# A change to a kernel

A Trainium2 kernel in raw Bass. Each change is traced through the code before it is run; then its result is given, and at the end why.

## The inputs

From the reference program:

~~~python
kernel_name = 'mk_gnn_resnorm_d2_gnn_r8_7613c3'
~~~

The reference program's inputs, by name, type and shape:

~~~text
x: float32 [12500, 32]
src: int32 [212500]
dst: int32 [212500]
edge_attr_32: float32 [212500, 32]
edge_type_86: int32 [212500]
L0_gnn_W1: float32 [96, 64]
L0_gnn_b1: float32 [64]
L0_gnn_W2: float32 [64, 32]
L0_gnn_b2: float32 [32]
L1_gnn_weight: float32 [16, 32, 32]
L1_gnn_w_comp: float32 [86, 16]
L1_gnn_self_loop_weight: float32 [32, 32]
L1_gnn_A1_w: float32 [32, 32]
L1_gnn_A1_b: float32 [32]
L1_gnn_A2_w: float32 [32, 32]
L1_gnn_A2_b: float32 [32]
L1_gnn_rel_emb: float32 [86, 32]
~~~

## The kernel

This version passes the check below. Parts that the changes do not touch are left out, as marked.

~~~python
from contextlib import ExitStack
import numpy as np
import concourse.bass as bass
from concourse import mybir
P = 128
N_NODES, N_EDGES = 12500, 212500
F = 32
HID = 64
BASES = 16
STREAMS = 4
LEN = 512
TILES = LEN // P
SLOTS = STREAMS * TILES
STEPS = -(-N_EDGES // (STREAMS * LEN))
STEPS += -STEPS % 8
STREAM = STEPS * LEN
EDGES = STREAMS * STREAM
ROW = EDGES // P
NODE_COLS = -(-N_NODES // P)
NODES = P * NODE_COLS
CHUNK = 14
CHUNKS = NODE_COLS // CHUNK
GROUPS = [(a, min(a + 4, CHUNK)) for a in range(0, CHUNK, 4)]
SHIFT = 16384
SEARCH = 11
SEARCHES = (NODE_COLS + 1) // SEARCH
EARLY_COLS = 5 * SEARCH - 1
HALVES = [(0, 1024), (1024, ROW)]
PARTS = 3
KCH = BASES // 4
BIG = 3.0e38
EPS = 1e-5
PRE = 8
C_BANK = [(2, 3, 6)[n % 3] for n in range(SLOTS - 1)] + [3]
C_FREE = [max(m for m in range(-SLOTS, n) if C_BANK[m % SLOTS] == C_BANK[n]) + 1 for n in range(SLOTS)]
G_BUFS = 8
IN_FLIGHT = 3
TURNS = ((5, 6, 8, 9), 11, 0)
LATE_TURNS = ((9, 11, 13, 14), 15, 2)
ZERO = 2 * ROW
N_ZERO = EDGES * F // (P * ZERO)
LATE = 2 * STREAMS * LEN + G_BUFS * LEN + 2 * STREAMS * LEN
LATE = max(LATE, ZERO + 3 * ROW + ROW + 1 + (NODE_COLS + 1) * P // 2)
fp32, bf16, i32 = mybir.dt.float32, mybir.dt.bfloat16, mybir.dt.int32
ALU = mybir.AluOpType
ACT = mybir.ActivationFunctionType
AX = mybir.AxisListType
def bc(ap, shape, axis):
    return ap.unsqueeze(axis).broadcast_to(shape)
class Step:
    def __init__(self, unroll, i, off):
        self.unroll, self.i, self.off = unroll, i, off
        self.known = isinstance(i, int)
        self.at = i * unroll + off
    def plus(self, n):
        return Step(self.unroll, self.i, self.off + n)
    def slot(self, n):
        return self.off % n
    def earlier(self, n):
        return self.i * (self.unroll // n) + self.off // n
    def exists(self):
        return not self.known or 0 <= self.at < STEPS
def run_steps(eng, body, unroll):
    for off in range(unroll):
        body(Step(unroll, 0, off))
    with eng.Fori(1, STEPS // unroll - 1) as i:
        for off in range(unroll):
            body(Step(unroll, i, off))
    for off in range(unroll):
        body(Step(unroll, STEPS // unroll - 1, off))
def build(nc, t):
    ctx = ExitStack()
    with ctx:
        def sb(name, shape, dt=fp32):
            return ctx.enter_context(nc.sbuf_tensor(name, shape, dt))
        def dram(name, shape, dt=fp32):
            return nc.dram_tensor(name, shape, dt, kind="Internal").ap()
        def sem(name):
            return ctx.enter_context(nc.semaphore(name))
        keep_dram = dram("keep_dram", [EDGES], bf16)
        type_dram = dram("type_dram", [EDGES], bf16)
        spread = dram("spread", [EDGES + NODES, F])
        max_rows = dram("max_rows", [EDGES, F])
        sum_rows = dram("sum_rows", [EDGES, 2 * F])
        h_dram = dram("h_dram", [NODES, 4 * F])
        y_dram = dram("y_dram", [NODES, F])
        ident = sb("ident", [P, P])
        w1 = sb("w1", [P, 3, 2, P])
        w2 = sb("w2", [P, 2, P])
        b1 = sb("b1", [P, 1])
        b2 = sb("b2", [P, F])
        a1w = sb("a1w", [P, F])
        a1b = sb("a1b", [P, 1])
# ... lines 94 to 109 left out
        early = sb("early", [P, 3 * NODE_COLS * F])
# ... lines 111 to 113 left out
        dst_i = early[:, 0:ROW].bitcast(i32)
        prev_i = early[:, ROW:2 * ROW].bitcast(i32)
        type_i = early[:, 2 * ROW:3 * ROW].bitcast(i32)
        keep_b = early[:, 3 * ROW:3 * ROW + ROW // 2].bitcast(bf16)
        type_b = early[:, 3 * ROW + ROW // 2:4 * ROW].bitcast(bf16)
        sel_f = early[:, 4 * ROW:4 * ROW + 2 * KCH * P].rearrange("p (k n) -> p k n", n=P)
        head = sb("head", [P, 1], i32)
        step_98 = sb("step_98", [P, P])
        minus_col = sb("minus_col", [P, NODE_COLS + 1])
        head_f = sb("head_f", [P, 1])
        head_col = sb("head_col", [P, NODE_COLS + 1])
        node_less = sb("node_less", [P, NODE_COLS + 1])
        rows_below = sb("rows_below", [P, NODE_COLS + 1])
# ... lines 127 to 143 left out
        node_c = sb("node_c", [P, CHUNK, F])
        stat_a = sb("stat_a", [P, CHUNK])
        stat_b = sb("stat_b", [P, CHUNK])
        stat_c = sb("stat_c", [P, CHUNK])
        last_rows = sb("last_rows", [P, 2, CHUNK, 2 * F])
        src_idx = sb("src_idx", [P, PRE, SLOTS], i32)
        xg = sb("xg", [P, 2, SLOTS, 4 * F])
        xg0 = xg[:, :, :, :].rearrange("p a k (b f) -> p (a k b f)", f=F).rearrange(
            "p (u k f) -> p u k f", u=PRE, f=F)
        ea = sb("ea", [P, 2, LEN])
        sp_in = sb("sp_in", [P, 2, SLOTS, F])
        keep = sb("keep", [P, 4, LEN], bf16)
        fresh = sb("fresh", [P, 2, LEN], bf16)
# ... lines 157 to 162 left out
        at = [0]
        def part(n):
            at[0] += n
            return late[:, at[0] - n:at[0]]
# ... lines 167 to 172 left out
        at[0] = 0
        zero = part(ZERO)
        lift = part(ROW)
        lift_parts = part(ROW + 1).bitcast(bf16).rearrange("p (c n) -> p c n", c=2)
        below = part((NODE_COLS + 1) * P // 2).bitcast(bf16).rearrange("p (t n) -> p t n", n=P)
        counted = part(ROW).bitcast(bf16).rearrange("p (u n) -> p u n", u=2)
        block_i = part(ROW).bitcast(i32)
        comp = sb("comp", [P, 2, 2, LEN], bf16)
        query, score, wmsg = (hid[:, k // 2, k % 2, :] for k in range(3))
        weight = xt
        node_t = hid[:, 1, 1, :]
        psum = ctx.enter_context(nc.psum_tensor("psum", [P, 8, 512], fp32))
        bank = [psum[:, i, :] for i in range(8)]
        loaded = sem("loaded")
        heads_in = sem("heads_in")
        search_in = sem("search_in")
        edges_in = sem("edges_in")
        filled = sem("filled")
        zeroed = sem("zeroed")
        parted = sem("parted")
# ... lines 193 to 204 left out
        dve_done = sem("dve_done")
# ... lines 206 to 227 left out
        gathered = [[sem(f"gathered{n}_{u}") for u in range((PRE, 2)[n])] for n in range(2)]
# ... lines 229 to 248 left out
        weight_ready = sem("weight_ready")
        coef_done = sem("coef_done")
        prod_ready = sem("prod_ready")
        msg_done = sem("msg_done")
        wmsg_ready = sem("wmsg_ready")
        src_copied = sem("src_copied")
        pool_issued = sem("pool_issued")
        waits_passed = {nc.sync: sem("sp_passed"), nc.gpsimd: sem("pool_passed")}
        N_CONST = 16
        N_SEARCH = 8
        block = ctx.enter_context(nc.Block())
        def wait_count(eng, s, semaphore, count):
            if s.known and count <= 0:
                return
            eng.wait_ge(semaphore, count)
            if not s.known and eng in waits_passed:
                eng.sem_inc(waits_passed[eng], 1)
        def wait_in(eng, s, semaphores, each=16):
            wait_count(eng, s, semaphores[s.slot(len(semaphores))], (s.earlier(len(semaphores)) + 1) * each)
        def wait_out(eng, s, semaphores, each=16):
            wait_count(eng, s, semaphores[s.slot(len(semaphores))], s.earlier(len(semaphores)) * each)
        def wait_step(eng, s, semaphore, each=1, lag=0, more=0):
            wait_count(eng, s, semaphore, (s.at - lag + 1) * each + more)
        found = [psum[:, 4 * u:4 * u + 4, :].rearrange("p b n -> p (b n)")[:, 0:ROW] for u in range(2)]
        rows_found = [psum[:, 4 * u + 3, 256:256 + NODE_COLS + 1] for u in range(2)]
        spread_v = spread[0:EDGES, :].rearrange("(s p k) f -> s p k f", s=STEPS, p=P)
        spread_heads = spread[0:STREAMS, :]
        max_v = max_rows.rearrange("(s p k) f -> s p k f", s=STEPS, p=P)
        sum_v = sum_rows.rearrange("(s p k) f -> s p k f", s=STEPS, p=P)
        keep_v = keep_dram.rearrange("(g s n) -> s g n", g=STREAMS, s=STEPS)
        type_v = type_dram.rearrange("(g s n) -> s g n", g=STREAMS, s=STEPS)
        ea_v = t["edge_t"].rearrange("p (s n) -> s p n", s=STEPS)
        idx_v = t["src_t"]
        h_nodes = h_dram.rearrange("(p t) (c f) -> p t c f", p=P, f=F)
        y_nodes = y_dram.rearrange("(p t) f -> p t f", p=P)
        full = N_NODES // NODE_COLS
        tail = N_NODES - full * NODE_COLS
        out_full = t["out"][0:full * NODE_COLS, :].rearrange("(p t) f -> p t f", p=full)
        out_tail = t["out"][full * NODE_COLS:, :].rearrange("(p t) f -> p t f", p=1)
        def border_rows(eng, table, n):
            ends = table[EDGES - STREAMS:EDGES, 0:F]
            eng.dma_start(border[:, :, :], ends.partition_broadcast(P)).then_inc(border_in[n], 16)
        @block.sync
        def _(sp):
            def index_load0(s):
                wait_out(sp, s, gathered[0], 16 * SLOTS)
                sp.dma_start(src_idx[:, s.slot(PRE), :], idx_v[s.at]).then_inc(idx_in[0][s.slot(PRE)], 16)
            for off in range(PRE):
                index_load0(Step(PRE, 0, off))
            sp.dma_start(heads4[:, :], t["heads4"]).then_inc(heads_in, 16)
            sp.dma_start(dst_i, t["dst_rows"]).then_inc(search_in, 16)
            sp.dma_start(block_i, t["block_rows"]).then_inc(search_in, 16)
            for tile, name in ((head, "head"), (step_98, "step_98"), (minus_col, "minus_col"),
                               (node_less, "node_less"), (node_half, "node_half"),
                               (spare_id, "spare_id")):
                sp.dma_start(tile[:, :], t[name]).then_inc(search_in, 16)
            sp.dma_start(prev_i, t["prev_rows"]).then_inc(edges_in, 16)
            sp.dma_start(type_i, t["type_rows"]).then_inc(edges_in, 16)
            for tile, name in ((row_id, "row_id"),
                               (ident, "ident"), (w1, "w1"), (w2, "w2"), (b1, "b1"), (a1w, "a1w"),
                               (a1b, "a1b"), (a2w, "a2w"), (self_w, "self_w"), (basis, "basis"),
                               (ones_blk, "ones_blk"), (sel_f, "sel"), (x, "x_nodes")):
                every = tuple(slice(None) for _ in tile.shape)
                sp.dma_start(tile[every], t[name]).then_inc(loaded, 16)
            sp.dma_start(b2[:, :], t["b2"].partition_broadcast(P)).then_inc(loaded, 16)
            sp.dma_start(a2b[:, :], t["a2b"].partition_broadcast(P)).then_inc(loaded, 16)
            sp.dma_start(rel[:, :], t["rel"]).then_inc(loaded, 16)
            sp.wait_ge(prepared, 2)
            sp.dma_start(keep_dram.rearrange("(p n) -> p n", p=P), keep_b).then_inc(prep_out, 16)
            sp.dma_start(type_dram.rearrange("(p n) -> p n", p=P), type_b).then_inc(prep_out, 16)
            sp.wait_ge(prep_out, 32)
            sp.wait_ge(ends_in, 16)
            sp.wait_ge(zeroed, 16 * N_ZERO)
            sp.dma_start(spread_heads, rows4[:, :]).then_inc(ends_out, 16)
            sp.wait_ge(x_spread, 16 * NODE_COLS)
            def keep_load(n, s):
                wait_step(sp, s, scanned[n], lag=4)
                for g in range(STREAMS):
                    sp.dma_start(keep[F * g:F * g + F, s.slot(4), :],
                                 keep_v[s.at][g].partition_broadcast(F)).then_inc(keep_in[n][s.slot(4)], 16)
            def loads0(s):
                index = s.plus(PRE - 2)
                if index.exists() and (not s.known or index.at >= PRE):
                    index_load0(index)
                wait_step(sp, s, s_turned[0], lag=2)
                sp.dma_start(sp_in[:, s.slot(2)], spread_v[s.at]).then_inc(spread_in[0][s.slot(2)], 16)
                wait_step(sp, s, hid_done, each=2, lag=2)
                sp.dma_start(ea[:, s.slot(2), :], ea_v[s.at]).then_inc(ea_in[s.slot(2)], 16)
                keep_load(0, s)
            run_steps(sp, loads0, PRE)
            for u in range(2):
                sp.wait_ge(stored[0][u], 16 * (STEPS // 2))
            border_rows(sp, max_rows, 0)
            for c in range(CHUNKS):
                cols = slice(c * CHUNK, (c + 1) * CHUNK)
                sp.wait_ge(node_ready, c + 1)
# ... lines 345 to 352 left out
            def loads1(s):
                wait_out(sp, s, gathered[1], 16 * SLOTS)
                sp.dma_start(src_idx[:, s.slot(2), :], idx_v[s.at]).then_inc(idx_in[1][s.slot(2)], 16)
                wait_step(sp, s, onehot_ready, lag=2)
                sp.dma_start(types[:, s.slot(2)], type_v[s.at].partition_broadcast(P)
                             ).then_inc(types_in[s.slot(2)], 16)
                wait_step(sp, s, s_turned[1], lag=2)
                sp.dma_start(sp_in[:, s.slot(2)], spread_v[s.at]).then_inc(spread_in[1][s.slot(2)], 16)
                keep_load(1, s)
            run_steps(sp, loads1, 4)
            for u in range(4):
                sp.wait_ge(stored[1][u], 16 * (STEPS // 4))
            border_rows(sp, sum_rows, 1)
            for c in range(CHUNKS):
# ... lines 367 to 375 left out
        def _(pool):
            calls = [0]
            def paced():
                if calls[0] >= IN_FLIGHT:
                    pool.wait_ge(pool_issued, calls[0] - IN_FLIGHT + 1)
                calls[0] += 1
            def gather(out, table, index, done):
                paced()
                pool.indirect_dma_start(out=out, out_offset=None, in_=table,
                                        in_offset=bass.IndirectOffsetOnAxis(ap=index, axis=0),
                                        engine_sem=pool_issued).then_inc(done, 16)
            def scatter(table, index, rows_, done):
                paced()
                pool.indirect_dma_start(out=table, out_offset=bass.IndirectOffsetOnAxis(ap=index, axis=0),
                                        in_=rows_, in_offset=None, engine_sem=pool_issued).then_inc(done, 16)
            def gathers0(s):
                wait_in(pool, s, idx_in[0])
                wait_step(pool, s, x_turned[0], lag=PRE)
                for k in range(SLOTS):
                    gather(xg0[:, s.slot(PRE), k, :], t["x_dram"], src_idx[:, s.slot(PRE), k:k + 1],
                           gathered[0][s.slot(PRE)])
            for off in range(PRE):
                gathers0(Step(PRE, 0, off))
            pool.wait_ge(heads_in, 16)
            gather(rows4[:, :], t["x_dram"], heads4[:, :], ends_in)
# ... lines 401 to 409 left out
            for u in range(2):
                pool.wait_ge(stored[0][u], 16 * (STEPS // 2))
            for c in range(CHUNKS):
                for k in range(c * CHUNK, (c + 1) * CHUNK):
# ... lines 414 to 421 left out
            def gathers1(s):
                wait_in(pool, s, idx_in[1])
                wait_step(pool, s, x_turned[1], each=STREAMS, lag=2)
                wait_step(pool, s, src_copied, lag=2)
                for k in range(SLOTS):
                    gather(xg[:, s.slot(2), k, :], h_dram, src_idx[:, s.slot(2), k:k + 1],
                           gathered[1][s.slot(2)])
            for n in range(STEPS):
                gathers1(Step(4, n // 4, n % 4))
            for u in range(4):
                pool.wait_ge(stored[1][u], 16 * (STEPS // 4))
            for c in range(CHUNKS):
                if c >= 2:
# ... lines 435 to 454 left out
            def store(n, s, tile, view):
                wait_step(act, s, o_ready[n])
                act.dma_start(view[s.at], tile).then_inc(stored[n][s.slot(len(stored[n]))], 16)
            def step0(s):
                u = s.slot(2)
                wait_step(act, s, x_turned[0])
                wait_step(act, s, hid_done, each=2, lag=2)
                act.copy(xt[:, u, :], bank[0][:, :]).then_inc(x_ready[0], 1)
                for q in range(2):
                    wait_step(act, s, hid_done, each=2, more=q - 1)
                    wait_step(act, s, v_done, lag=2)
                    act.activation(hid[:, u, q, :], bank[2 + q][:, :], ACT.Relu,
                                   bias=b1[:, 0:1]).then_inc(relu_done, 1)
                wait_step(act, s, o_turned[0])
                wait_out(act, s, stored[0])
                act.copy(out0[:, u].rearrange("p k f -> p (k f)"), bank[5][:, :]).then_inc(o_ready[0], 1)
                store(0, s, out0[:, u], max_v)
            run_steps(act, step0, PRE)
            def layer_norm(n):
                act.wait_ge(centred, n + 1)
                act.activation(node_c[:, :, :], node_b[:, :, :], ACT.Square).then_inc(squared, 1)
                act.wait_ge(var_ready, n + 1)
                act.activation(stat_b[:, :], stat_a[:, :], ACT.Sqrt, bias=eps[:, 0:1],
                               scale=1.0 / F).then_inc(dev_ready, 1)
# ... lines 479 to 490 left out
            def comp_copies(s):
                for q in range(2):
                    wait_step(act, s, comp_done)
                    wait_step(act, s, coef_done, each=SLOTS, lag=2)
                    act.copy(comp[:, s.slot(2), q, :], bank[q][:, :]).then_inc(comp_ready, 1)
            def x4_copy(s, g):
                wait_step(act, s, x_turned[1], each=STREAMS, more=g - 3)
                wait_step(act, s, prod_ready, each=SLOTS, lag=2)
                wait_step(act, s, key_done, lag=2)
                act.copy(x4[:, s.slot(2), g, :], bank[g % 2][:, :]).then_inc(x_ready[1], 1)
            def attend(s):
                wait_step(act, s, sum_done)
                wait_step(act, s, wmsg_ready, lag=2)
                act.activation(weight[:, s.slot(2), :], bank[1][:, :], ACT.Tanh, scale=float(F) ** -0.5
                               ).then_inc(weight_ready, 1)
            def src_copy(s):
                wait_in(act, s, gathered[1], 16 * SLOTS)
                wait_out(act, s, stored[1])
                act.copy(out1[:, s.slot(4), :, F:2 * F], xg[:, s.slot(2), :, 0:F]).then_inc(src_copied, 1)
            def finish(s):
                wait_step(act, s, o_turned[1])
                act.copy(out1[:, s.slot(4), :, 0:F], bank[4][:, :].rearrange("p (k f) -> p k f", f=F)
                         ).then_inc(o_ready[1], 1)
                wait_step(act, s, src_copied)
                store(1, s, out1[:, s.slot(4)], sum_v)
# ... lines 516 to 539 left out
        def _(dve):
            done = [0]
            def link(ins):
                done[0] += 1
                ins.then_inc(dve_done, 1)
                dve.wait_ge(dve_done, done[0])
# ... lines 546 to 551 left out
            dve.tensor_tensor(lift_parts[:, 1, 0:ROW], lift, lift_parts[:, 0, 0:ROW], ALU.subtract
                              ).then_inc(lifted, 1)
            dve.memset(lift_parts[:, 0, ROW:ROW + 1], 1.0).then_inc(lifted, 1)
            link(dve.tensor_copy(head_f[:, :], head[:, :]))
            link(dve.tensor_scalar(head_col[:, :], minus_col[:, :], head_f[:, 0:1], None, ALU.add))
            def count(k):
                for q, (a, b) in enumerate(HALVES):
                    dve.wait_ge(fetched[0], 2 * (k // 2) + q + 1)
                    if k > 0:
                        dve.wait_ge(dve_counted, 2 * (k // 2) + q - 1)
                    dve.tensor_scalar(counted[:, 0, a:b], found[0][:, a:b], node_less[:, k:k + 1], None,
                                      ALU.is_lt, ALU.add, accum_out=inside[:, q, k:k + 1]
                                      ).then_inc(dve_counted, 1)
            def table_row(edge, out, a, b):
                link(dve.tensor_scalar(out, edge, float(STREAMS), None, ALU.mult))
                for g in range(1, STREAMS):
                    link(dve.tensor_scalar(past[:, a:b], edge, float(g * STREAM), float(1 - EDGES), ALU.is_ge,
                                           ALU.mult))
                    link(dve.tensor_tensor(out, out, past[:, a:b], ALU.add))
            def place_nodes(a, b):
# ... lines 572 to 582 left out
                link(dve.tensor_scalar(inside[:, 0, odd], inside[:, 0, odd], 0.5, 0.5 * ROW, ALU.mult, ALU.add))
                dve.wait_ge(rows_read, 2 if a == 0 else 4)
                link(dve.scalar_tensor_tensor(first[:, new], rows_below[:, new], float(ROW), inside[:, 0, new],
                                              ALU.mult, ALU.add))
                begin, end = first[:, a:b], first[:, a + 1:b + 1]
                row, spare = place[:, a:b], spare_id[:, a:b]
                link(dve.tensor_tensor(has[:, a:b], end, begin, ALU.is_gt))
                table_row(begin, row, a, b)
                link(dve.tensor_tensor(row, row, spare, ALU.subtract))
                link(dve.tensor_tensor(row, row, has[:, a:b], ALU.mult))
                link(dve.tensor_tensor(row, row, spare, ALU.add))
                dve.tensor_copy(place_i[:, a:b], row).then_inc(placed, 1)
            next_count = 0
            for c in range(SEARCHES):
                cols = slice(c * SEARCH, (c + 1) * SEARCH)
                dve.tensor_tensor(below[:, cols, :], bc(step_98[:, :], [P, SEARCH, P], 1),
                                  bc(head_col[:, cols], [P, SEARCH, P], 2), ALU.is_gt).then_inc(below_ready, 1)
                if c == 1:
                    dve.wait_ge(edges_in, 32)
                    dve.tensor_tensor(keep_b, dst_i, prev_i, ALU.is_equal).then_inc(prepared, 1)
                    dve.tensor_copy(type_b, type_i).then_inc(prepared, 1)
                while next_count < c * SEARCH:
                    count(next_count)
                    next_count += 2
                if c * SEARCH == EARLY_COLS + 1:
                    place_nodes(0, EARLY_COLS)
            while next_count < NODE_COLS + 1:
                count(next_count)
# ... lines 611 to 631 left out
            dve.tensor_copy(sel[:, :, :], sel_f[:, :, :]).then_inc(parted, 1)
            def before(s, tile, start=0.0):
                u = s.slot(2)
                return start if s.known and s.at == 0 else tile[:, 1 - u, LEN - 1:LEN]
            def spread_scan(n, s, b):
                wait_in(dve, s, keep_in[n], 16 * STREAMS)
                wait_step(dve, s, s_turned[n])
                wait_step(dve, s, d_ready[n], lag=1)
                dve.tensor_tensor_scan(dt_[:, s.slot(2), :], keep[:, s.slot(4), :], bank[b][:, :],
                                       before(s, dt_), ALU.mult, ALU.add).then_inc(d_ready[n], 1)
            def step0(s):
                u = s.slot(2)
                wait_step(dve, s, hid_done, each=2, lag=2)
                spread_scan(0, s, 1)
                wait_step(dve, s, scanned[0], lag=2)
                dve.tensor_scalar(fresh[:, u, :], keep[:, s.slot(4), :], -1.0, BIG, ALU.add, ALU.mult
                                  ).then_inc(fresh_ready, 1)
                wait_step(dve, s, v_done)
                wait_step(dve, s, fresh_ready)
                wait_step(dve, s, o_turned[0], lag=2)
                wait_step(dve, s, scanned[0], lag=1)
                dve.tensor_tensor_scan(scan[:, u, :], fresh[:, u, :], bank[4][:, :], before(s, scan, -BIG),
                                       ALU.add, ALU.max).then_inc(scanned[0], 1)
            run_steps(dve, step0, PRE)
            shape = [P, CHUNK, F]
            def layer_norm(n, out):
                link(dve.tensor_reduce(stat_a[:, :], node_a[:, :, :], AX.X, ALU.add))
                link(dve.tensor_scalar(stat_c[:, :], stat_a[:, :], 1.0 / F, None, ALU.mult))
                dve.tensor_tensor(node_b[:, :, :], node_a[:, :, :], bc(stat_c[:, :], shape, 2), ALU.subtract
                                  ).then_inc(centred, 1)
                dve.wait_ge(centred, n + 1)
                dve.wait_ge(squared, n + 1)
                dve.tensor_reduce(stat_a[:, :], node_c[:, :, :], AX.X, ALU.add).then_inc(var_ready, 1)
                dve.wait_ge(dev_ready, n + 1)
                link(dve.reciprocal(stat_c[:, :], stat_b[:, :]))
                dve.tensor_tensor(out, node_b[:, :, :], bc(stat_c[:, :], shape, 2), ALU.mult
                                  ).then_inc(node_ready, 1)
                dve.wait_ge(node_ready, n + 1)
            dve.wait_ge(border_in[0], 16)
            for c in range(CHUNKS):
# ... lines 672 to 684 left out
                dve.tensor_tensor(y[:, cols, :], bank[7][:, 0:CHUNK * F].rearrange("p (t f) -> p t f", f=F),
                                  bc(a2b[:, :], shape, 1), ALU.add).then_inc(y_ready, 1)
            def one_hot(s):
                wait_in(dve, s, types_in)
                wait_step(dve, s, rel_done, lag=2)
                dve.tensor_scalar(onehot[:, s.slot(2), :, :], types[:, s.slot(2), :, :], row_id[:, 0:1], None,
                                  ALU.is_equal).then_inc(onehot_ready, 1)
            def find_query(s):
                wait_step(dve, s, d_ready[1])
                wait_step(dve, s, rel_done)
                wait_step(dve, s, score_ready, lag=1)
                dve.tensor_tensor(query, dt_[:, s.slot(2), :], bank[5][:, :], ALU.add).then_inc(query_ready, 1)
            def find_score(s):
                wait_step(dve, s, query_ready)
                wait_step(dve, s, key_done)
                wait_step(dve, s, sum_done, lag=1)
                dve.scalar_tensor_tensor(score, bank[0][:, :], a1b[:, 0:1], query, ALU.add, ALU.mult
                                         ).then_inc(score_ready, 1)
# ... lines 703 to 709 left out
            def weigh(s):
                wait_step(dve, s, msg_done, each=KCH)
                wait_step(dve, s, weight_ready)
                wait_step(dve, s, scanned[1], lag=1)
                dve.scalar_tensor_tensor(wmsg, weight[:, s.slot(2), :], 0.0, bank[7][:, :], ALU.max, ALU.mult
                                         ).then_inc(wmsg_ready, 1)
            def sum_scan(s):
                wait_step(dve, s, wmsg_ready)
                wait_step(dve, s, o_turned[1], lag=2)
                dve.tensor_tensor_scan(scan[:, s.slot(2), :], keep[:, s.slot(4), :], wmsg, before(s, scan),
                                       ALU.mult, ALU.add).then_inc(scanned[1], 1)
# ... lines 721 to 745 left out
            for c in range(CHUNKS):
# ... lines 747 to 755 left out
                dve.tensor_tensor(node_a[:, :, :], v, bank[7][:, 0:CHUNK * F].rearrange("p (t f) -> p t f", f=F),
                                  ALU.add).then_inc(added, 1)
                dve.wait_ge(added, c + 1)
                link(dve.tensor_tensor(node_b[:, :, :], node_a[:, :, :], bc(has[:, cols], shape, 2), ALU.mult))
# ... lines 760 to 763 left out
        def _(pe):
            pe.wait_ge(lifted, 2)
            for k in range(NODE_COLS + 1):
# ... lines 767 to 771 left out
                for q, half in enumerate(HALVES):
# ... lines 773 to 779 left out
                    if q == 1:
                        last_ = pe.matmul(rows_found[u][:, k:k + 1], below[:, k, :],
                                          lift_parts[:, 0, ROW:ROW + 1], start=True, stop=True)
                    last_.then_inc(fetched[u], 1)
            pe.wait_ge(loaded, 16 * N_CONST)
            pe.wait_ge(parted, 1)
            def spread_turn(n, s, b):
                wait_in(pe, s, spread_in[n])
                out = bank[b][:, :].rearrange("p (n j) -> p j n", j=TILES)
                for j in range(TILES):
                    last_ = pe.transpose(out[:, j, :], sp_in[:, s.slot(2), j * STREAMS:(j + 1) * STREAMS, :],
                                         ident[:, :])
                last_.then_inc(s_turned[n], 1)
            def scan_turn(n, s, b):
                wait_step(pe, s, scanned[n])
                wait_step(pe, s, o_ready[n], lag=1)
                src = scan[:, s.slot(2), :].rearrange("p (n j) -> p j n", j=TILES)
                for j in range(TILES):
                    last_ = pe.transpose(bank[b][:, P * j:P * j + P], src[:, j, :], ident[:, :])
                last_.then_inc(o_turned[n], 1)
            def step0(s):
                u = s.slot(2)
                wait_in(pe, s, gathered[0], 16 * SLOTS)
                wait_step(pe, s, x_ready[0], lag=1)
                out = bank[0][:, :].rearrange("p (n j) -> p j n", j=TILES)
                for j in range(TILES):
                    last_ = pe.transpose(out[:, j, :], xg0[:, s.slot(PRE), j * STREAMS:(j + 1) * STREAMS, :],
                                         ident[:, :])
                last_.then_inc(x_turned[0], 1)
                wait_step(pe, s, d_ready[0], lag=1)
                spread_turn(0, s, 1)
                wait_step(pe, s, x_ready[0])
                wait_in(pe, s, ea_in)
                for q in range(2):
                    wait_step(pe, s, relu_done, each=2, lag=1, more=q - 1)
                    for k, rhs in enumerate((xt, ea, dt_)):
                        if rhs is dt_:
                            wait_step(pe, s, d_ready[0])
                        last_ = pe.matmul(bank[2 + q][:, :], w1[:, (0, 2, 1)[k], q, :], rhs[:, u, :],
                                          start=k == 0, stop=k == 2)
                    last_.then_inc(hid_done, 1)
                wait_step(pe, s, scanned[0], lag=1)
                for q in range(2):
                    wait_step(pe, s, relu_done, each=2, more=q - 1)
                    last_ = pe.matmul(bank[4][:, :], w2[:, q, :], hid[:, u, q, :], start=q == 0, stop=q == 1)
                last_.then_inc(v_done, 1)
                scan_turn(0, s, 5)
            run_steps(pe, step0, PRE)
            def node_map(n, source, weights):
                if n > 0:
                    pe.wait_ge(turned_sb, n)
                for k, (a, b) in enumerate(GROUPS):
                    m = F * (b - a)
                    last_ = pe.transpose(bank[6][0:m, P * k:P * k + P], source[:, a:b, :], ident[:, :])
                last_.then_inc(turned, 1)
                pe.wait_ge(turned_sb, n + 1)
                for k, (a, b) in enumerate(GROUPS):
                    m = F * (b - a)
                    last_ = pe.matmul(bank[7][:, F * a:F * b], node_t[0:m, P * k:P * k + P],
                                      weights[0:m, 0:m], start=True, stop=True)
                last_.then_inc(mapped, 1)
            for c in range(CHUNKS):
                pe.wait_ge(node_ready, c + 1)
# ... lines 843 to 845 left out
            def coef(s, n):
                k, g = divmod(n, STREAMS)
                wait_step(pe, s, prod_ready, each=SLOTS, lag=1, more=C_FREE[n])
                pe.matmul(bank[C_BANK[n]][:, :], sel[:, (g % 2) * KCH + k, :], comp[:, s.slot(2), g // 2, :],
                          start=True, stop=True).then_inc(coef_done, 1)
            def messages(s, k):
                wait_step(pe, s, prod_ready, each=SLOTS, more=(k + 1) * STREAMS - SLOTS)
                if k == 0:
                    wait_step(pe, s, wmsg_ready, lag=1)
                for g in range(STREAMS):
                    last_ = pe.matmul(bank[7][F * g:F * g + F, :], basis[:, k, :],
                                      prod[:, (k * STREAMS + g) % G_BUFS, :], start=k == 0, stop=k == KCH - 1,
                                      tile_position=(0, F * g))
                last_.then_inc(msg_done, 1)
            def score_sum(s):
                wait_step(pe, s, score_ready)
                pe.matmul(bank[1][:, :], ones_blk[:, :], score, start=True, stop=True).then_inc(sum_done, 1)
            def compose(s):
# ... lines 864 to 866 left out
                for g in range(STREAMS):
                    o = 64 * (g % 2)
                    last_ = pe.matmul(bank[g // 2][o:o + 64, :], comp_lhs[:, :], onehot[:, s.slot(2), g, :],
                                      start=True, stop=True, tile_position=(0, o))
                last_.then_inc(comp_done, 1)
            def relate(s):
                wait_step(pe, s, onehot_ready)
# ... lines 874 to 891 left out
            def find_key(s):
                wait_step(pe, s, x_ready[1], each=STREAMS)
                for g in range(STREAMS):
                    last_ = pe.matmul(bank[0][F * g:F * g + F, :], a1w[:, :], x4[:, s.slot(2), g, :],
                                      start=True, stop=True, tile_position=(0, F * g))
                last_.then_inc(key_done, 1)
# ... lines 898 to 937 left out
def _blocks(a, n):
    r, c = a.shape
    out = np.zeros((n * r, n * c), a.dtype)
    for i in range(n):
        out[i * r:(i + 1) * r, i * c:(i + 1) * c] = a
    return out
def kernel(x, src, dst, edge_attr_32, edge_type_86, L0_gnn_W1, L0_gnn_b1, L0_gnn_W2, L0_gnn_b2,
# ... lines 945 to 951 left out
    x_pad = np.concatenate([xs, np.zeros((NODES - N_NODES, F), f32)])
    src_pad = np.concatenate([src, np.zeros(pad, src.dtype)])
    dst_pad = np.concatenate([dst, np.full(pad, NODES, dst.dtype)])
    type_pad = np.concatenate([types, np.zeros(pad, types.dtype)])
    attr_pad = np.concatenate([attr, np.zeros((pad, F), f32)])
    prev = np.concatenate([np.full(1, -1, dst.dtype), dst_pad[:-1]])
    W1 = np.asarray(L0_gnn_W1).reshape(3, F, HID)
    w1 = np.zeros((P, 3, 2, P), f32)
    w2 = np.zeros((P, 2, P), f32)
    for g in range(STREAMS):
        q, o = g // 2, HID * (g % 2)
        w1[F * g:F * g + F, :, q, o:o + HID] = W1.transpose(1, 0, 2)
        w2[o:o + HID, q, F * g:F * g + F] = np.asarray(L0_gnn_W2)
# ... lines 965 to 972 left out
    rel[:n_types, :F] = np.asarray(L1_gnn_rel_emb)
    rel[:n_types, F:] = np.asarray(L1_gnn_w_comp)
    nodes = (np.arange(P)[:, None] * NODE_COLS + np.arange(NODE_COLS + 1)[None, :]).astype(f32)
    arrays = {
        "x_dram": x_pad,
        "x_nodes": x_pad.reshape(P, NODE_COLS, F),
        "src_t": src_pad.reshape(STREAMS, STEPS, P, TILES).transpose(1, 2, 3, 0).reshape(STEPS, P, SLOTS),
        "dst_rows": dst_pad.reshape(P, ROW),
        "prev_rows": prev.reshape(P, ROW),
        "type_rows": type_pad.reshape(P, ROW),
        "block_rows": np.concatenate([np.full(ROW, SHIFT, dst.dtype), dst_pad[:-ROW]]).reshape(P, ROW),
        "head": dst_pad[::ROW].reshape(P, 1),
        "step_98": np.tile(nodes[:, 0], (P, 1)),
        "minus_col": np.tile(-np.arange(NODE_COLS + 1, dtype=f32), (P, 1)),
        "heads4": dst_pad[::STREAM].reshape(STREAMS, 1),
        "edge_t": attr_pad.reshape(STREAMS, STREAM, F).transpose(0, 2, 1).reshape(P, STREAM),
        "w1": w1,
        "w2": w2,
        "b1": np.tile(np.asarray(L0_gnn_b1), 2).reshape(P, 1),
        "b2": np.asarray(L0_gnn_b2),
        "a1w": np.concatenate([np.asarray(L1_gnn_A1_w).T, np.zeros((P - F, F), f32)]),
        "a1b": np.tile(np.asarray(L1_gnn_A1_b), 4).reshape(P, 1),
# ... lines 995 to 1009 left out
    t = {k: nc.dram_tensor("in_" + k, a.shape, mybir.dt.from_np(a.dtype), kind="ExternalInput").ap()
         for k, a in arrays.items()}
    t["out"] = nc.dram_tensor("out", (N_NODES, F), fp32, kind="ExternalOutput").ap()
# ... lines 1013 to 1016 left out
~~~

## The check

Each version is built for the chip and then run in the instruction-level simulator with its race detector on. The run must end, and the outputs must be finite and agree with the reference within bounds. A version can fail by a data race, a semaphore race, a deadlock, NaN or inf, wrong values, a read of memory that it has not written, or a refusal by the build. The simulator fills memory that was never written with NaN and refuses most reads of bytes that still belong to an earlier tile.

## Change 1, to the kernel above

~~~diff
--- before.py
+++ after.py
@@ -31,6 +31,12 @@
 BIG = 3.0e38
 EPS = 1e-5
 PRE = 8
+HOT = 2
+COLD = SLOTS - HOT
+FIRST_HOT = 6
+PICK = 14
+CLASSES = NODES // (PICK * P)
+HOT_COLS = STEPS * HOT
 C_BANK = [(2, 3, 6)[n % 3] for n in range(SLOTS - 1)] + [3]
 C_FREE = [max(m for m in range(-SLOTS, n) if C_BANK[m % SLOTS] == C_BANK[n]) + 1 for n in range(SLOTS)]
 G_BUFS = 8
@@ -84,6 +90,7 @@
         sum_rows = dram("sum_rows", [EDGES, 2 * F])
         h_dram = dram("h_dram", [NODES, 4 * F])
         y_dram = dram("y_dram", [NODES, F])
+        class_dram = dram("class_dram", [STEPS * HOT * P])
         ident = sb("ident", [P, P])
         w1 = sb("w1", [P, 3, 2, P])
         w2 = sb("w2", [P, 2, P])
@@ -117,6 +124,10 @@
         keep_b = early[:, 3 * ROW:3 * ROW + ROW // 2].bitcast(bf16)
         type_b = early[:, 3 * ROW + ROW // 2:4 * ROW].bitcast(bf16)
         sel_f = early[:, 4 * ROW:4 * ROW + 2 * KCH * P].rearrange("p (k n) -> p k n", n=P)
+        hot_at = 4 * ROW + 2 * KCH * P
+        hot_i, hot_f, div_i, div_f = (early[:, hot_at + 2 * HOT_COLS * k:hot_at + 2 * HOT_COLS * (k + 1)]
+                                      for k in range(4))
+        hot_i, div_i, over = hot_i.bitcast(i32), div_i.bitcast(i32), hot_i
         head = sb("head", [P, 1], i32)
         step_98 = sb("step_98", [P, P])
         minus_col = sb("minus_col", [P, NODE_COLS + 1])
@@ -147,6 +158,10 @@
         stat_c = sb("stat_c", [P, CHUNK])
         last_rows = sb("last_rows", [P, 2, CHUNK, 2 * F])
         src_idx = sb("src_idx", [P, PRE, SLOTS], i32)
+        class_id = sb("class_id", [P, CLASSES])
+        lane_id = sb("lane_id", [P, PICK])
+        lane = sb("lane", [P, HOT_COLS])
+        lane_hot = sb("lane_hot", [P, HOT, PICK])
         xg = sb("xg", [P, 2, SLOTS, 4 * F])
         xg0 = xg[:, :, :, :].rearrange("p a k (b f) -> p (a k b f)", f=F).rearrange(
             "p (u k f) -> p u k f", u=PRE, f=F)
@@ -177,12 +192,21 @@
         below = part((NODE_COLS + 1) * P // 2).bitcast(bf16).rearrange("p (t n) -> p t n", n=P)
         counted = part(ROW).bitcast(bf16).rearrange("p (u n) -> p u n", u=2)
         block_i = part(ROW).bitcast(i32)
+        at[0] = 0
+        x_hot = part(ZERO)[:, 0:NODE_COLS * F].rearrange("p (c n) -> p c n", c=CLASSES)
+        x_parts = part(PARTS * NODE_COLS * F // 2).bitcast(bf16).rearrange("p (c q n) -> p c q n", c=CLASSES, q=PARTS)
+        x_rest = part(2 * PICK * F).rearrange("p (k n) -> p k n", k=2)
+        class_in = part(2 * HOT * P).rearrange("p (u n) -> p u n", u=2)
+        class_hot = part(CLASSES * HOT * P).bitcast(bf16).rearrange("p (u c n) -> p u c n", u=2, c=CLASSES)
+        picks = part(HOT * PICK * F).rearrange("p (t h f) -> p t h f", t=HOT, h=PICK)
         comp = sb("comp", [P, 2, 2, LEN], bf16)
         query, score, wmsg = (hid[:, k // 2, k % 2, :] for k in range(3))
         weight = xt
         node_t = hid[:, 1, 1, :]
         psum = ctx.enter_context(nc.psum_tensor("psum", [P, 8, 512], fp32))
         bank = [psum[:, i, :] for i in range(8)]
+        hot_bank = psum[:, 8 - HOT:8, 0:PICK * F].rearrange("p t (h f) -> p t h f", f=F)
+        lane_v = lane[:, :].rearrange("p (s t) -> p s t", t=HOT)
         loaded = sem("loaded")
         heads_in = sem("heads_in")
         search_in = sem("search_in")
@@ -252,6 +276,17 @@
         msg_done = sem("msg_done")
         wmsg_ready = sem("wmsg_ready")
         src_copied = sem("src_copied")
+        hot_in = sem("hot_in")
+        class_ready = sem("class_ready")
+        class_out = sem("class_out")
+        x_hot_in = sem("x_hot_in")
+        parts_ready = sem("parts_ready")
+        classes_in = [sem(f"classes_in{u}") for u in range(2)]
+        hot_built = sem("hot_built")
+        hot_done = sem("hot_done")
+        hot_read = sem("hot_read")
+        hot_ready = sem("hot_ready")
+        lane_ready = sem("lane_ready")
         pool_issued = sem("pool_issued")
         waits_passed = {nc.sync: sem("sp_passed"), nc.gpsimd: sem("pool_passed")}
         N_CONST = 16
@@ -265,6 +300,11 @@
                 eng.sem_inc(waits_passed[eng], 1)
         def wait_in(eng, s, semaphores, each=16):
             wait_count(eng, s, semaphores[s.slot(len(semaphores))], (s.earlier(len(semaphores)) + 1) * each)
+        def gathered0(s, use):
+            whole = 16 * HOT if s.slot(PRE) < FIRST_HOT else 0
+            return (s.earlier(PRE) + use) * 16 * COLD + whole
+        def hot(s):
+            return not s.known or FIRST_HOT <= s.at < STEPS
         def wait_out(eng, s, semaphores, each=16):
             wait_count(eng, s, semaphores[s.slot(len(semaphores))], s.earlier(len(semaphores)) * each)
         def wait_step(eng, s, semaphore, each=1, lag=0, more=0):
@@ -279,6 +319,7 @@
         type_v = type_dram.rearrange("(g s n) -> s g n", g=STREAMS, s=STEPS)
         ea_v = t["edge_t"].rearrange("p (s n) -> s p n", s=STEPS)
         idx_v = t["src_t"]
+        class_v = class_dram.rearrange("(s n) -> s n", s=STEPS)
         h_nodes = h_dram.rearrange("(p t) (c f) -> p t c f", p=P, f=F)
         y_nodes = y_dram.rearrange("(p t) f -> p t f", p=P)
         full = N_NODES // NODE_COLS
@@ -291,7 +332,8 @@
         @block.sync
         def _(sp):
             def index_load0(s):
-                wait_out(sp, s, gathered[0], 16 * SLOTS)
+                if not s.known or s.at >= PRE:
+                    wait_count(sp, s, gathered[0][s.slot(PRE)], gathered0(s, 0))
                 sp.dma_start(src_idx[:, s.slot(PRE), :], idx_v[s.at]).then_inc(idx_in[0][s.slot(PRE)], 16)
             for off in range(PRE):
                 index_load0(Step(PRE, 0, off))
@@ -302,6 +344,10 @@
                                (node_less, "node_less"), (node_half, "node_half"),
                                (spare_id, "spare_id")):
                 sp.dma_start(tile[:, :], t[name]).then_inc(search_in, 16)
+            sp.dma_start(hot_i[:, 0:HOT_COLS], t["hot_rows"]).then_inc(hot_in, 16)
+            sp.dma_start(hot_i[:, HOT_COLS:], t["hot_cols"]).then_inc(hot_in, 16)
+            sp.dma_start(class_id[:, :], t["class_id"]).then_inc(hot_in, 16)
+            sp.dma_start(lane_id[:, :], t["lane_id"]).then_inc(hot_in, 16)
             sp.dma_start(prev_i, t["prev_rows"]).then_inc(edges_in, 16)
             sp.dma_start(type_i, t["type_rows"]).then_inc(edges_in, 16)
             for tile, name in ((row_id, "row_id"),
@@ -320,7 +366,15 @@
             sp.wait_ge(ends_in, 16)
             sp.wait_ge(zeroed, 16 * N_ZERO)
             sp.dma_start(spread_heads, rows4[:, :]).then_inc(ends_out, 16)
+            sp.dma_start(x_hot, t["x_hot"]).then_inc(x_hot_in, 16)
+            sp.wait_ge(class_ready, 1)
+            sp.dma_start(class_dram.rearrange("(p n) -> p n", p=P), div_f[:, 0:HOT_COLS]).then_inc(class_out, 16)
+            sp.wait_ge(class_out, 16)
             sp.wait_ge(x_spread, 16 * NODE_COLS)
+            def class_load(s):
+                wait_step(sp, s, hot_built, lag=2, more=-FIRST_HOT)
+                sp.dma_start(class_in[:, s.slot(2), :], class_v[s.at].partition_broadcast(P)
+                             ).then_inc(classes_in[s.slot(2)], 16)
             def keep_load(n, s):
                 wait_step(sp, s, scanned[n], lag=4)
                 for g in range(STREAMS):
@@ -335,6 +389,8 @@
                 wait_step(sp, s, hid_done, each=2, lag=2)
                 sp.dma_start(ea[:, s.slot(2), :], ea_v[s.at]).then_inc(ea_in[s.slot(2)], 16)
                 keep_load(0, s)
+                if hot(s.plus(4)):
+                    class_load(s.plus(4))
             run_steps(sp, loads0, PRE)
             for u in range(2):
                 sp.wait_ge(stored[0][u], 16 * (STEPS // 2))
@@ -391,7 +447,7 @@
             def gathers0(s):
                 wait_in(pool, s, idx_in[0])
                 wait_step(pool, s, x_turned[0], lag=PRE)
-                for k in range(SLOTS):
+                for k in range(COLD if s.at >= FIRST_HOT else SLOTS):
                     gather(xg0[:, s.slot(PRE), k, :], t["x_dram"], src_idx[:, s.slot(PRE), k:k + 1],
                            gathered[0][s.slot(PRE)])
             for off in range(PRE):
@@ -592,6 +648,16 @@
                 link(dve.tensor_tensor(row, row, has[:, a:b], ALU.mult))
                 link(dve.tensor_tensor(row, row, spare, ALU.add))
                 dve.tensor_copy(place_i[:, a:b], row).then_inc(placed, 1)
+            def find_classes():
+                dve.wait_ge(hot_in, 64)
+                link(dve.tensor_copy(hot_f, hot_i))
+                link(dve.tensor_scalar(div_i, hot_f, 0.5, 1.0 / PICK, ALU.add, ALU.mult))
+                link(dve.tensor_copy(div_f, div_i))
+                link(dve.tensor_scalar(div_f, div_f, float(PICK), None, ALU.mult))
+                link(dve.tensor_tensor(over, div_f, hot_f, ALU.is_gt))
+                link(dve.scalar_tensor_tensor(div_f, over, -float(PICK), div_f, ALU.mult, ALU.add))
+                dve.tensor_tensor(lane[:, :], hot_f[:, HOT_COLS:], div_f[:, HOT_COLS:], ALU.subtract
+                                  ).then_inc(class_ready, 1)
             next_count = 0
             for c in range(SEARCHES):
                 cols = slice(c * SEARCH, (c + 1) * SEARCH)
@@ -601,6 +667,8 @@
                     dve.wait_ge(edges_in, 32)
                     dve.tensor_tensor(keep_b, dst_i, prev_i, ALU.is_equal).then_inc(prepared, 1)
                     dve.tensor_copy(type_b, type_i).then_inc(prepared, 1)
+                if c == 2:
+                    find_classes()
                 while next_count < c * SEARCH:
                     count(next_count)
                     next_count += 2
@@ -639,6 +707,30 @@
                 wait_step(dve, s, d_ready[n], lag=1)
                 dve.tensor_tensor_scan(dt_[:, s.slot(2), :], keep[:, s.slot(4), :], bank[b][:, :],
                                        before(s, dt_), ALU.mult, ALU.add).then_inc(d_ready[n], 1)
+            def split(c):
+                link(dve.tensor_copy(x_parts[:, c, 0, :], x_hot[:, c, :]))
+                link(dve.tensor_tensor(x_rest[:, 0, :], x_hot[:, c, :], x_parts[:, c, 0, :], ALU.subtract))
+                link(dve.tensor_copy(x_parts[:, c, 1, :], x_rest[:, 0, :]))
+                link(dve.tensor_tensor(x_rest[:, 1, :], x_rest[:, 0, :], x_parts[:, c, 1, :], ALU.subtract))
+                dve.tensor_copy(x_parts[:, c, 2, :], x_rest[:, 1, :]).then_inc(parts_ready, 1)
+            def build_hot(s):
+                u = s.slot(2)
+                wait_count(dve, s, classes_in[u], (s.earlier(2) - FIRST_HOT // 2 + 1) * 16)
+                wait_step(dve, s, hot_done, each=HOT, lag=2, more=-HOT * FIRST_HOT)
+                size = [P, CLASSES, HOT * P]
+                dve.tensor_tensor(class_hot[:, u, :, :], bc(class_in[:, u, :], size, 1),
+                                  bc(class_id[:, :], size, 2), ALU.is_equal).then_inc(hot_built, 1)
+            def pick_hot(s, lanes):
+                size = [P, HOT, PICK, F]
+                dve.tensor_tensor(lane_hot[:, :, :], bc(lane_id[:, :], size[:3], 1), bc(lanes, size[:3], 2),
+                                  ALU.is_equal).then_inc(lane_ready, 1)
+                wait_step(dve, s, lane_ready, more=-FIRST_HOT)
+                wait_step(dve, s, hot_done, each=HOT, more=-HOT * FIRST_HOT)
+                wait_step(dve, s, hot_ready, lag=1, more=-FIRST_HOT)
+                dve.tensor_tensor(picks, hot_bank, bc(lane_hot[:, :, :], size, 3), ALU.mult).then_inc(hot_read, 1)
+                wait_step(dve, s, hot_read, more=-FIRST_HOT)
+                dve.tensor_reduce(xg0[:, s.slot(PRE), COLD:SLOTS, :], picks.rearrange("p t h f -> p t f h"), AX.X,
+                                  ALU.add).then_inc(hot_ready, 1)
             def step0(s):
                 u = s.slot(2)
                 wait_step(dve, s, hid_done, each=2, lag=2)
@@ -646,12 +738,22 @@
                 wait_step(dve, s, scanned[0], lag=2)
                 dve.tensor_scalar(fresh[:, u, :], keep[:, s.slot(4), :], -1.0, BIG, ALU.add, ALU.mult
                                   ).then_inc(fresh_ready, 1)
+                if s.known and 2 * s.at < CLASSES + 1:
+                    if s.at == 0:
+                        dve.wait_ge(x_hot_in, 16)
+                    for c in range(2 * s.at, min(2 * s.at + 2, CLASSES)):
+                        split(c)
+                if hot(s.plus(3)):
+                    build_hot(s.plus(3))
                 wait_step(dve, s, v_done)
                 wait_step(dve, s, fresh_ready)
                 wait_step(dve, s, o_turned[0], lag=2)
                 wait_step(dve, s, scanned[0], lag=1)
                 dve.tensor_tensor_scan(scan[:, u, :], fresh[:, u, :], bank[4][:, :], before(s, scan, -BIG),
                                        ALU.add, ALU.max).then_inc(scanned[0], 1)
+                if hot(s.plus(2)):
+                    n = s.plus(2)
+                    pick_hot(n, lane_v[:, n.at, :])
             run_steps(dve, step0, PRE)
             shape = [P, CHUNK, F]
             def layer_norm(n, out):
@@ -797,9 +899,26 @@
                 for j in range(TILES):
                     last_ = pe.transpose(bank[b][:, P * j:P * j + P], src[:, j, :], ident[:, :])
                 last_.then_inc(o_turned[n], 1)
+            def hot_tiles(s, a, b):
+                for n in range(a, b):
+                    tile, c = divmod(n, CLASSES)
+                    if c == 0:
+                        wait_step(pe, s, hot_read, lag=1, more=-FIRST_HOT)
+                        if tile == 0:
+                            wait_step(pe, s, hot_built, more=-FIRST_HOT)
+                            if s.known and s.at == FIRST_HOT:
+                                pe.wait_ge(parts_ready, CLASSES)
+                    for q in range(PARTS):
+                        last_ = pe.matmul(bank[8 - HOT + tile][:, 0:PICK * F],
+                                          class_hot[:, s.slot(2), c, P * tile:P * tile + P], x_parts[:, c, q, :],
+                                          start=c == 0 and q == 0, stop=c == CLASSES - 1 and q == PARTS - 1)
+                    if c == CLASSES - 1:
+                        last_.then_inc(hot_done, 1)
             def step0(s):
                 u = s.slot(2)
-                wait_in(pe, s, gathered[0], 16 * SLOTS)
+                wait_count(pe, s, gathered[0][s.slot(PRE)], gathered0(s, 1))
+                if hot(s):
+                    wait_step(pe, s, hot_ready, more=-FIRST_HOT)
                 wait_step(pe, s, x_ready[0], lag=1)
                 out = bank[0][:, :].rearrange("p (n j) -> p j n", j=TILES)
                 for j in range(TILES):
@@ -808,6 +927,8 @@
                 last_.then_inc(x_turned[0], 1)
                 wait_step(pe, s, d_ready[0], lag=1)
                 spread_turn(0, s, 1)
+                if hot(s.plus(2)):
+                    hot_tiles(s.plus(2), 0, 5)
                 wait_step(pe, s, x_ready[0])
                 wait_in(pe, s, ea_in)
                 for q in range(2):
@@ -818,11 +939,15 @@
                         last_ = pe.matmul(bank[2 + q][:, :], w1[:, (0, 2, 1)[k], q, :], rhs[:, u, :],
                                           start=k == 0, stop=k == 2)
                     last_.then_inc(hid_done, 1)
+                if hot(s.plus(2)):
+                    hot_tiles(s.plus(2), 5, 8)
                 wait_step(pe, s, scanned[0], lag=1)
                 for q in range(2):
                     wait_step(pe, s, relu_done, each=2, more=q - 1)
                     last_ = pe.matmul(bank[4][:, :], w2[:, q, :], hid[:, u, q, :], start=q == 0, stop=q == 1)
                 last_.then_inc(v_done, 1)
+                if hot(s.plus(2)):
+                    hot_tiles(s.plus(2), 8, HOT * CLASSES)
                 scan_turn(0, s, 5)
             run_steps(pe, step0, PRE)
             def node_map(n, source, weights):
@@ -955,6 +1080,7 @@
     type_pad = np.concatenate([types, np.zeros(pad, types.dtype)])
     attr_pad = np.concatenate([attr, np.zeros((pad, F), f32)])
     prev = np.concatenate([np.full(1, -1, dst.dtype), dst_pad[:-1]])
+    src_t = src_pad.reshape(STREAMS, STEPS, P, TILES).transpose(1, 2, 3, 0).reshape(STEPS, P, SLOTS)
     W1 = np.asarray(L0_gnn_W1).reshape(3, F, HID)
     w1 = np.zeros((P, 3, 2, P), f32)
     w2 = np.zeros((P, 2, P), f32)
@@ -976,7 +1102,7 @@
     arrays = {
         "x_dram": x_pad,
         "x_nodes": x_pad.reshape(P, NODE_COLS, F),
-        "src_t": src_pad.reshape(STREAMS, STEPS, P, TILES).transpose(1, 2, 3, 0).reshape(STEPS, P, SLOTS),
+        "src_t": src_t,
         "dst_rows": dst_pad.reshape(P, ROW),
         "prev_rows": prev.reshape(P, ROW),
         "type_rows": type_pad.reshape(P, ROW),
@@ -984,6 +1110,11 @@
         "head": dst_pad[::ROW].reshape(P, 1),
         "step_98": np.tile(nodes[:, 0], (P, 1)),
         "minus_col": np.tile(-np.arange(NODE_COLS + 1, dtype=f32), (P, 1)),
+        "hot_rows": src_t[:, :, COLD:].transpose(0, 2, 1).reshape(P, HOT_COLS),
+        "hot_cols": src_t[:, :, COLD:].transpose(1, 0, 2).reshape(P, HOT_COLS),
+        "class_id": PICK * (P * np.arange(CLASSES, dtype=f32)[None, :] + np.arange(P, dtype=f32)[:, None]),
+        "lane_id": np.tile(np.arange(PICK, dtype=f32), (P, 1)),
+        "x_hot": x_pad.reshape(CLASSES, P, PICK * F).transpose(1, 0, 2),
         "heads4": dst_pad[::STREAM].reshape(STREAMS, 1),
         "edge_t": attr_pad.reshape(STREAMS, STREAM, F).transpose(0, 2, 1).reshape(P, STREAM),
         "w1": w1,
~~~

### Trace

1. The diff in order, no judgement yet.
 - Constants: HOT=2, COLD=14, FIRST_HOT=6, PICK=14, CLASSES=12544/1792=7, HOT_COLS=104*2=208 (STEPS=104, ROW=1664, NODE_COLS=98).
 - Memory: `class_dram` [26624]; four hot blocks in `early`; tiles `class_id`, `lane_id`, `lane`, `lane_hot`; a third layout of `late`; `hot_bank` in banks 6 and 7.
 - Twelve semaphores, and the helpers `gathered0` and `hot`.
 - SP: new gather wait in `index_load0`, hot loads, `x_hot`, the `class_dram` store, `class_load`.
 - Pool: 14 gathers instead of 16 from step 6.
 - DVE: `find_classes`, `split`, `build_hot`, `pick_hot`.
 - PE: `hot_tiles` in three portions per step, and waits on `gathered0` and `hot_ready`.
 - Host: `src_t`, hot indices, `class_id`, `lane_id`, `x_hot`.

2. Sizes. `early` has 9408 words. hot_at=6656+1024=7680, and four blocks of 416 end at 9344, so they fit past `sel_f`. `late` has max(12288, 16321)=16321 words. The new layout runs: x_hot 0..3328, x_parts to 8032, x_rest to 8928, class_in to 9440, class_hot to 11232, picks to 12128. The bf16 views match: 9408=7*3*448 and 3584=2*7*256. The standalone tiles add about 1 KiB; their total with hidden tiles cannot be formed.

3. Does the new `late` layout overwrite live data? `x_hot` covers `zero`, and its DMA follows `sp.wait_ge(zeroed, 16 * N_ZERO)`. `x_parts` covers `lift`, `lift_parts` and part of `below`, which PE reads in the search. The first `split` is in DVE step 0, after `spread_scan(0, s, 1)`, which waits for `s_turned[0]`>=1. PE issues that transpose after all its search matmuls, and the Trainium skill's TensorE page states that matmuls start and complete in program order. The first class_in DMA is in SP step 2, behind `wait_step(sp, s, s_turned[0], lag=2)`, value 1. The same event protects it.

4. Is layer 1 safe on the same bytes? `types` loads begin after `stored[0]` reaches its final counts. The last stores depend on `o_turned`, and PE's last `hot_tiles` (n=103 at step 101) and DVE's last pick come before. The hidden views of `early` (lines 111 to 113) are not printed; `sel_f` already occupies 6656..7680 in the same period, and the hot bytes are last read by the store behind `class_out`. Nothing printed contradicts that placement.

5. Index arithmetic in `find_classes`. The tuple assignment evaluates the right side first, so `over` is the fp32 view of the hot_i bytes, dead after the copy to hot_f. (v+0.5)/14 converted to int32 is floor or, by rounding, floor+1; `is_gt` and the -14 correction remove the second case. For v=13: 0.964 may become 1, 14>13, result 0, lane 13. Every dependent pair has a `link`. SP stores `div_f` after `class_ready`, whose instruction comes after the last link on div_f.

6. Is `lane` visible to the later `pick_hot`? DVE does not wait on `class_ready` itself. SP does, before every `keep_load`, and DVE waits `keep_in` before any pick. That chain orders the write.

7. Layout of the data. hot_rows is (104,2,128) flattened, so `class_v[s]` holds tile 0's 128 edges, then tile 1's. hot_cols is (128,104,2), so `lane_v[:, s, :]` is [P,2]. `x_hot[p,c]` holds nodes 14*(128c+p) onward, and class_id[p,c]=14*(128c+p). The one-hot matmul therefore yields the 14 rows of the edge's class on the edge's partition, and the lane mask chooses one. Three bf16 parts keep about 24 bits. Padding source 0 gives node 0, like the gather it replaces.

8. `gathered0`. Slot 0: first use 16 gathers, 256; formula (0+1)*224+32=256. Step 8: 224+224+32=480=256+224. Slots 6 and 7: 224, then 448. At the last block earlier=12: slot 0 wants 13*224+32=2944, which is 256+12*224. The index reload with use=0 wants exactly the previous total. The Pool condition `s.at >= FIRST_HOT` must be a Python integer; `paced` keeps a Python call count, so these calls are unrolled. The count closes.

9. Class loads. n=6 is loaded at SP step 2; its wait count is 6-2+1-6=-1, skipped. n=8 waits `hot_built`>=1, meaning the build of 6, before reusing slot 0. `build_hot(6)` in DVE step 3 waits (3-3+1)*16=16 on classes_in[0]; n=50 waits (25-3+1)*16=368, the 23rd even load. n=103 is loaded at SP step 99 and built at DVE step 100; `hot` refuses 104 and above. In the symbolic blocks, i=1..11 gives at most 99, so `not s.known` is safe.

10. `class_hot` reuse. `build_hot(8)` waits `hot_done` (8-2+1)*2-12=2, both tiles of 6. Those are made in PE step 4; DVE step 5 asks for them. Already awaited by pick 6 at the end of DVE step 4.

11. PE banks and groups. Layer 0 uses banks 0 to 5; hot tiles use 6 and 7, 448 fp32=1792 bytes each. Portions 0..5, 5..8, 8..14 carry tile 0 through n=6 and tile 1 from n=7. Each bank has one group open, with one `start` and 21 matmuls; the interleaved ones target other banks. Tile starts wait `hot_read` of the previous n (7 waits 1). PE step 4 waits `parts_ready`>=7; splits in DVE steps 0..3 make 2+2+2+1=7. Search readers of banks 4 to 7 precede the ACT relu that PE already awaited.

12. Is there a wait cycle? At step s, DVE's pick(s+2) needs `hot_done`, which PE produces after `v_done(s)` and before `scan_turn`. For these tiles PE waits for hot_read(s+1), made in DVE step s-1, hot_built(s+2), also step s-1, and at step 4 `parts_ready`, made in DVE steps 0 to 3. PE step s needs hot_ready(s), made in DVE step s-2. SP step s needs hot_built(s+2), DVE step s-1. All dependencies point backwards.

13. `pick_hot` operands. `picks` is [P,2,14,32] with one PSUM input (strides 512,32,1) and one broadcast SBUF input; the PSUM page allows one PSUM tensor input. The reduce goes over h to [P,2,32], matching xg0[:, slot, 14:16, :]. `lane_ready`, `hot_read` and `hot_ready` waits order the three dependent operations and the reuse of `picks`. Writing slot n%8 needs PE to have turned n-8; DVE holds `v_done(n-2)`, later in PE order. From step 6 on Pool writes columns 0 to 13 only.

14. One open question is `lane_v[:, n.at, :]` with `n.at` from a loop register: an SBUF operand of DVE at a dynamic offset, new in this kernel. The PSUM page of the Trainium skill describes engine operands at register-held offsets, so the form exists. The largest symbolic index is 11*8+7+2=97 of 104, in range. The number of registers this costs cannot be read off the code.

15. Weighing: no fault was found in counts, aliases, banks or values. The riskiest access is the DVE write of xg0 columns 14 and 15 beside Pool's gathers, closed by `wait_step(pe, s, hot_ready, more=-FIRST_HOT)` and the `v_done` wait. The remaining doubt is the build's handling of the dynamic lane operand. The forecast is a pass.

Verdict before the run: it passes the check (chance of passing: 73 in 100).

### Result

The version passed the check. It also gave the right result on a Trainium2 chip.

## Why change 1 passed

A near version failed with a data race:

~~~text
RaceCondition: Single-core race (core 0)
READ(lane_hot) without proper synchronization with prior op WRITE(lane_hot) which is DVE instruction #329, but this READ is only synchronized with DVE instructions through #326.
Prior Instruction I-17776 : DVE TensorTensor out=[dt.float32@lane_hot_set:[[28, 128], [1, 28]]] in=[dt.float32@lane_id_set:[[14, 128], [0, 2], [1, 14]], dt.float32@lane_set:R[DVE_tmp_17779][[208, 128], [1, 2], [0, 14]]] op=AluOpType.is_equal  update:S[dve_done]++1
[cut]
~~~

From that version to this one:

~~~diff
--- before.py
+++ after.py
@@ -287,4 +287,5 @@
         hot_read = sem("hot_read")
         hot_ready = sem("hot_ready")
+        lane_ready = sem("lane_ready")
         pool_issued = sem("pool_issued")
         waits_passed = {nc.sync: sem("sp_passed"), nc.gpsimd: sem("pool_passed")}
@@ -722,6 +723,7 @@
             def pick_hot(s, lanes):
                 size = [P, HOT, PICK, F]
-                link(dve.tensor_tensor(lane_hot[:, :, :], bc(lane_id[:, :], size[:3], 1), bc(lanes, size[:3], 2),
-                                       ALU.is_equal))
+                dve.tensor_tensor(lane_hot[:, :, :], bc(lane_id[:, :], size[:3], 1), bc(lanes, size[:3], 2),
+                                  ALU.is_equal).then_inc(lane_ready, 1)
+                wait_step(dve, s, lane_ready, more=-FIRST_HOT)
                 wait_step(dve, s, hot_done, each=HOT, more=-HOT * FIRST_HOT)
                 wait_step(dve, s, hot_ready, lag=1, more=-FIRST_HOT)
@@ -905,5 +907,6 @@
                         if tile == 0:
                             wait_step(pe, s, hot_built, more=-FIRST_HOT)
-                            pe.wait_ge(parts_ready, CLASSES)
+                            if s.known and s.at == FIRST_HOT:
+                                pe.wait_ge(parts_ready, CLASSES)
                     for q in range(PARTS):
                         last_ = pe.matmul(bank[8 - HOT + tile][:, 0:PICK * F],
~~~

`pick_hot` writes `lane_hot`, and the very next DVE instruction multiplies by it. `run_steps` puts this body inside `eng.Fori`, so the loop's instructions are traced once and rerun.

The near version wrapped the write in `link`, which waits for the Python number `done[0]` on `dve_done`. That number is frozen at tracing, while every trip adds increments. After the first loop trip the semaphore is already past it, so the wait holds nothing. The message fits: the write carries `S[dve_done]++1`, is DVE instruction #329, and the READ is synchronized only through #326. The reader is likely the multiply into `picks`, and the trip likely a repeated one; the message names neither.

Here the write increments `lane_ready` and `wait_step(dve, s, lane_ready, more=-FIRST_HOT)` asks for `s.at + 1 - 6`: 1 for n=6, 98 for n=103. The count follows the loop register, and 98 picks give exactly 98 increments.

The rule of stale counts comes from the code. That DVE order alone does not make a read after a write safe is stated by the Trainium skill's VectorE page. `split` keeps `link` safely: its guard `s.known` with `2 * s.at < CLASSES + 1` confines it to unrolled steps 0 to 3. This version also ran correctly on a chip; no chip run of the near one is shown.

The trace in hindsight. Step 13 decided it: it named the `lane_ready`, `hot_read` and `hot_ready` waits as ordering the three dependent DVE operations. It did not recount `lane_ready` or say why a per-step count is needed inside the loop, and step 15 ranked the `xg0` columns as the riskiest access instead.



Step 8 on Pool's unrolled calls, step 4 on the hidden views of `early`, and step 11 on the search readers of banks 4 to 7 rested on left-out lines. The pass settles step 14's doubt: the register-offset `lane` operand builds, and the near message prints it as `R[DVE_tmp_17779]`.

To carry over. When a dependent pair of VectorE instructions is added inside a loop traced once, check that the wait between them counts by the loop step, as `wait_step` does, and not by a Python counter frozen at tracing, as `link` does.
